# Graph network: node normalisation and products, edge segment sums, attention softmax

A Trainium2 kernel in raw Bass, and a series of changes to it. Each change is traced through the code, then its result is given.

The kernel runs in phases, and each phase starts with `fresh_semaphores`, which clears the semaphores and, where the phase asks for it, primes some of them with credits. `node_phase` walks G + 1 groups of P * NJ nodes through two-slot buffers: SP loads A, Y and X and stores results, gpsimd adds A and Y, and the vector engine computes statistics and normalises. The scalar engine takes square roots and applies activations, while the tensor engine transposes and multiplies through `psA` and `psB`. `pipelined` issues each engine's stages with a fixed lag in groups, with an unrolled start and end around a `Fori` over pairs of groups. Each hand-off in its loops is a semaphore count that grows with the group number, and most primed credits stand for buffers that are free at the start.

## The inputs

The reference program's inputs, by name, type and shape:

~~~text
x: float32 [50000, 128]
src: int32 [50000]
dst: int32 [50000]
edge_attr_64: float32 [50000, 64]
edge_weight: float32 [50000]
node_vec: float32 [50000]
L0_gnn_W0: float32 [128, 128]
L0_gnn_b0: float32 [128]
L0_gnn_W1: float32 [128, 128]
L0_gnn_b1: float32 [128]
L0_gnn_W2: float32 [128, 128]
L0_gnn_b2: float32 [128]
L0_gnn_g0: float32 [128]
L0_gnn_be0: float32 [128]
L0_gnn_g1: float32 [128]
L0_gnn_be1: float32 [128]
L1_gnn_Wt: float32 [1, 64]
L1_gnn_bt: float32 [64]
L1_gnn_Wq1: float32 [128, 128]
L1_gnn_bq1: float32 [128]
L1_gnn_Wk1: float32 [128, 128]
L1_gnn_bk1: float32 [128]
L1_gnn_Wv1: float32 [128, 128]
L1_gnn_bv1: float32 [128]
L1_gnn_We1: float32 [128, 128]
L1_gnn_Wskip1: float32 [128, 128]
L1_gnn_bskip1: float32 [128]
L1_gnn_Wq2: float32 [128, 128]
L1_gnn_bq2: float32 [128]
L1_gnn_Wk2: float32 [128, 128]
L1_gnn_bk2: float32 [128]
L1_gnn_Wv2: float32 [128, 128]
L1_gnn_bv2: float32 [128]
L1_gnn_We2: float32 [128, 128]
L1_gnn_Wskip2: float32 [128, 128]
L1_gnn_bskip2: float32 [128]
~~~

## The kernel

This version passes the check below. Parts that the changes do not touch are left out, as marked.

~~~python
import math
from contextlib import ExitStack
import concourse.bass as bass
from concourse import mybir
F32 = mybir.dt.float32
I32 = mybir.dt.int32
U32 = mybir.dt.uint32
ALU = mybir.AluOpType
ACT = mybir.ActivationFunctionType
AX = mybir.AxisListType
P = 128
NJ = 8
EG = 7
HALF = NJ // 2
BANK = 512
HEADS = 4
EPS = 1e-5
W0COLS = 132
BIG = 1.0e38
NO_NODE = 65536
MAGIC = 1.5 * 2.0 ** 23
TWO_PI_HI = 6.28125
TWO_PI_LO = 2.0 * math.pi - TWO_PI_HI
class Steps:
    def __init__(self, sem, per_group):
        self.sem, self.per_group = sem, per_group
    def start(self, g):
        self.g, self.k = g, 0
    def mark(self, ins):
        ins.then_inc(self.sem, 1)
        self.k += 1
    def wait(self, eng):
        eng.wait_ge(self.sem, self.g * self.per_group + self.k)
    def end(self):
        assert self.k == self.per_group, (self.k, self.per_group)
class State:
    pass
def fresh_semaphores(nc, st, names, primed=None, gpsimd_dma=()):
    assert len(names) <= len(st.pool)
    nc.gpsimd.sem_clear(range(st.pool[0].num, st.pool[-1].num + 1))
    sems = dict(zip(names, st.pool))
    for name, credit in (primed or {}).items():
        nc.gpsimd.sem_inc(sems[name], credit)
    nc.all_engine_barrier()
    for name in gpsimd_dma:
        sems[name] = st.ctx.enter_context(nc.semaphore(f"{name}_{st.phase}"))
    return sems
def setup_phase(nc, st, a):
    N, E, EC, NR = st.N, st.E, st.EC, st.NR
    full = E // EC
    rest = E - full * EC
    s = fresh_semaphores(nc, st, ["fill", "load", "load2", "zero", "step", "diag", "bc", "diag2", "tri", "msgpad"])
    with ExitStack() as ctx:
        sb = lambda n, sh, d=F32: ctx.enter_context(nc.sbuf_tensor(n, sh, d))
        dst_i = sb("dst_i", [P, EC], I32)
        zeros = sb("zeros", [P, EC * W0COLS // 8])
# ... lines 57 to 63 left out
        n_w = 0
        @block.gpsimd
        def _(pool):
            nc.gpsimd.memset(zeros[:, :], 0.0).then_inc(s["fill"], 1)
            nc.gpsimd.memset(st.src_i[:, :], 0).then_inc(s["fill"], 1)
            nc.gpsimd.memset(dst_i[:, :], NO_NODE).then_inc(s["fill"], 1)
            nc.gpsimd.memset(next_i[:, :], NO_NODE + 1).then_inc(s["fill"], 1)
            nc.gpsimd.memset(st.ew[:, :], 0.0).then_inc(s["fill"], 1)
            nc.gpsimd.memset(st.nv[:, :], 0.0).then_inc(s["fill"], 1)
            nc.gpsimd.memset(st.ident[:, :], 0.0).then_inc(s["fill"], 1)
            nc.gpsimd.memset(st.tri[:, :], 1.0).then_inc(s["fill"], 1)
            nc.gpsimd.memset(st.ones[:, :], 1.0).then_inc(s["fill"], 1)
            nc.gpsimd.memset(st.eps[:, :], EPS).then_inc(s["fill"], 1)
            nc.gpsimd.memset(st.half_pi[:, :], math.pi / 2).then_inc(s["fill"], 1)
            pool.wait_ge(s["fill"], 11)
            nc.gpsimd.affine_select(out=st.ident[:, :], in_=st.ident[:, :], compare_op=ALU.not_equal, fill=1.0,
                                    base=0, pattern=[[-1, P]], channel_multiplier=1).then_inc(s["tri"], 1)
            nc.gpsimd.affine_select(out=st.tri[:, :], in_=st.tri[:, :], compare_op=ALU.is_gt, fill=0.0,
                                    base=0, pattern=[[1, P]], channel_multiplier=-1).then_inc(s["tri"], 1)
        @block.sync
        def _(sp):
# ... lines 85 to 98 left out
            TD = st.TD
# ... lines 100 to 125 left out
        def _(act):
            act.dma_start(st.msg[0:E, :].rearrange("(p r) d -> p (r d)", p=16),
                          a["edge_attr_64"].rearrange("(p r) d -> p (r d)", p=16),
                          max_dma_last_dim=32768).then_inc(s["msgpad"], 16)
            act.wait_ge(s["fill"], 11)
            pad = (P * EC - E) * st.MD // 16
            act.dma_start(st.msg[E:P * EC, :].rearrange("(p r) d -> p (r d)", p=16),
                          zeros[0:16, 0:pad]).then_inc(s["msgpad"], 16)
            n = 0
            for table, width in ((st.agg0, W0COLS), (st.agg, P)):
                view = table.rearrange("(p r) d -> p (r d)", p=P)
                piece = EC * width // 8
                for k in range(8):
                    act.dma_start(view[:, k * piece:(k + 1) * piece], zeros[:, 0:piece]).then_inc(s["zero"], 16)
                    n += 1
            act.wait_ge(s["zero"], 16 * n)
            act.wait_ge(s["msgpad"], 32)
        @block.vector
        def _(dve):
            chain = Steps(s["step"], 99)
            chain.start(0)
            def link(ins):
                chain.mark(ins)
                chain.wait(dve)
            dve.wait_ge(s["load2"], 16 * 9)
# ... lines 151 to 165 left out
            link(nc.vector.tensor_scalar(st.penn[:, :], st.contn[:, :], BIG, -BIG, ALU.mult, ALU.add))
            first, last = st.dstf[:, 0:1], st.dstf[:, EC - 1:EC]
            link(nc.vector.tensor_scalar(st.in_first[:, :], st.dstf[:, :], first, None, ALU.is_equal))
            link(nc.vector.tensor_scalar(st.in_last[:, :], st.dstf[:, :], last, None, ALU.is_equal))
            link(nc.vector.tensor_tensor(ends[:, 0:1], first, last, ALU.not_equal))
            link(nc.vector.tensor_scalar(st.two_ended[:, :], ends[:, 0:1], 1.0, None, ALU.mult))
            link(nc.vector.tensor_tensor(ends[:, 1:2], ends[:, 0:1], lastf[:, EC - 1:EC], ALU.max))
            link(nc.vector.tensor_scalar(ends[:, 2:3], ends[:, 1:2], -float(NO_NODE), float(NO_NODE),
                                         ALU.mult, ALU.add))
            link(nc.vector.tensor_tensor(ends[:, 3:4], ends[:, 2:3], first, ALU.add))
            link(nc.vector.tensor_copy(st.carry_to[:, :], ends[:, 3:4]))
            link(nc.vector.tensor_copy(st.carry_from[:, :], first))
            dve.wait_ge(s["tri"], 2)
            link(nc.vector.tensor_scalar(diag[:, 0, :], st.ident[:, :], first, None, ALU.mult))
            chain.mark(nc.vector.tensor_scalar(diag[:, 1, :], st.ident[:, :], last, None, ALU.mult))
            dve.sem_inc(s["diag2"], 1)
            chain.wait(dve)
            nc.vector.memset(ends[:, 0:1], 0.0).then_inc(s["diag"], 1)
            dve.wait_ge(s["bc"], 1)
            for m, (row, col) in enumerate(((0, first), (1, first), (0, last), (1, last))):
                link(nc.vector.tensor_scalar(st.same[:, m, :], st.psA[:, 0, row * P:(row + 1) * P], col, None,
                                             ALU.is_equal))
            link(nc.vector.tensor_tensor(st.carry[:, :], st.same[:, 2, :], st.tri[:, :], ALU.mult))
            link(nc.vector.tensor_scalar(st.pen_same[:, :, :], st.same[:, :, :], BIG, -BIG, ALU.mult, ALU.add))
        @block.tensor
        def _(pe):
            pe.wait_ge(s["diag"], 1)
            nc.tensor.matmul(st.psA[:, 0, 0:P], st.ones[:, :], diag[:, 0, :], start=True, stop=True)
            nc.tensor.matmul(st.psA[:, 0, P:2 * P], st.ones[:, :], diag[:, 1, :],
                             start=True, stop=True).then_inc(s["bc"], 1)
def pipelined(eng, groups, stages, hi=None):
    deepest = max(lag for _, lag in stages)
    lo = -(-deepest // 2)
    hi = groups // 2 if hi is None else hi
    def step(k):
        for body, lag in stages:
            if 0 <= k - lag < groups:
                body(k - lag, (k - lag) % 2, (k - lag) // 2)
    for k in range(2 * lo):
        step(k)
    with eng.Fori(lo, hi) as pair:
        for c in range(2):
            for body, lag in stages:
                d = (c - lag) // 2
                body(2 * pair + (c - lag), (c - lag) % 2, pair + d if d else pair)
    for k in range(2 * hi, groups + deepest):
        step(k)
def node_phase(nc, st, kind, agg=None, add=None, resid=None, bias=None, w=None, wide=None, affine=None,
               stores=(), final=None, first_table=False):
    N, NR, G = st.N, st.NR, st.NGROUPS - 1
    norm = kind in ("first", "deg", "sage")
    sage = kind in ("deg", "sage")
    has_z = kind != "first"
    nload = (agg is not None) + (add is not None) + (resid is not None)
    wide_n = wide is not None
    units = NJ if wide_n else NJ // HALF
    ocols = BANK if wide_n else (W0COLS if first_table else P)
    names = ["loaded0", "loaded1", "z_ready", "step", "stats", "std", "normed", "tposed", "h_ready", "y_done",
             "y_out", "nv_put", "stored0", "stored1", "z_out", "z_stored0", "z_stored1", "ones",
             "fence", "o_free", "z_free", "taken", "step_b"]
    nst = len(stores)
    primed = dict(z_ready=2, normed=2 * NJ, tposed=2 * NJ, h_ready=4, y_done=2 * units, y_out=4,
                  o_free=2, z_free=2, taken=2)
    s = fresh_semaphores(nc, st, names, primed)
    loaded = (s["loaded0"], s["loaded1"])
    stored = (s["stored0"], s["stored1"])
    z_stored = (s["z_stored0"], s["z_stored1"])
    acols = W0COLS if kind == "deg" else P
    ycols = W0COLS if kind == "deg" else P
    grouped = lambda t: t.rearrange("(g p j) d -> p g j d", p=P, j=NJ)
    with ExitStack() as ctx:
        sb = lambda n, sh, d=F32: ctx.enter_context(nc.sbuf_tensor(f"{n}_{st.phase}", sh, d))
        A = sb("A", [P, 2, NJ, acols]) if agg is not None else None
        Y = sb("Y", [P, 2, NJ, ycols]) if add is not None else None
        X = sb("X", [P, 2, NJ, P]) if resid is not None else None
        Z = sb("Z", [P, 2, NJ, P]) if has_z else X
        S = sb("S", [P, 2, NJ, P]) if sage else Z
        nrm = sb("nrm", [P, 2, NJ, P]) if norm else Z
        bn = sb("bn", [P, 2, NJ, 6])
        mv = sb("mv", [P, 2, NJ, 2])
        std = sb("std", [P, 2, NJ])
        rstd = sb("rstd", [P, 2, NJ])
        deg1 = sb("deg1", [P, 2, NJ])
        inv = sb("inv", [P, 2, NJ])
        hT = sb("hT", [P, 2, NJ * P]) if kind != "final" else None
        O = sb("O", [P, 2, NJ, ocols]) if kind != "final" else None
        psA, psB = st.psA, st.psB
        block = ctx.enter_context(nc.Block())
        def load(sp, g, slot, tail):
            for tile, table in ((A, agg), (Y, add), (X, resid)):
                if tile is None:
                    continue
                if table.shape[0] == N and tail:
                    src = table[G * P * NJ:N, :].rearrange("(p j) d -> p j d", j=NJ)
                    sp.dma_start(tile[0:st.TAILP, slot, :, :], src).then_inc(loaded[slot], 16)
                else:
                    src = grouped(table[0:G * P * NJ, :]) if table.shape[0] == N else grouped(table)
                    sp.dma_start(tile[:, slot:slot + 1, :, :].rearrange("p g j d -> p g (j d)"),
                                 src[:, bass.ds(g, 1), :, :].rearrange("p g j d -> p g (j d)")
                                 ).then_inc(loaded[slot], 16)
        def consumed(sp, g):
            if norm:
                sp.wait_ge(s["normed"], g * NJ + NJ + 2 * NJ)
            elif kind == "final":
                sp.wait_ge(s["z_out"], g + 1)
            else:
                sp.wait_ge(s["z_ready"], g + 3)
        @block.sync
        def _(sp):
            def z_out(g, slot, i):
                sp.wait_ge(s["z_out"], g + 1)
                if final.shape[0] == N and isinstance(g, int) and g == G:
                    sp.dma_start(final[G * P * NJ:N, :].rearrange("(p j) d -> p j d", j=NJ),
                                 Z[0:st.TAILP, slot, :, :]).then_inc(z_stored[slot], 16)
                else:
                    dst = grouped(final[0:G * P * NJ, :]) if final.shape[0] == N else grouped(final)
                    sp.dma_start(dst[:, bass.ds(g, 1), :, :].rearrange("p g j d -> p g (j d)"),
                                 Z[:, slot:slot + 1, :, :].rearrange("p g j d -> p g (j d)")
                                 ).then_inc(z_stored[slot], 16)
            def z_retire(g, slot, i):
                sp.wait_ge(z_stored[slot], 16 * (i + 1))
                sp.sem_inc(s["z_free"], 1)
            def load_next(g, slot, i):
                if isinstance(g, int) and g + 2 > G:
                    return
                consumed(sp, g)
                load(sp, g + 2, slot, isinstance(g, int) and g + 2 == G)
            def y_out(g, slot, i):
                sp.wait_ge(s["y_out"], (g + 1) * units + 4)
                if first_table:
                    sp.wait_ge(s["nv_put"], g + 1)
                for table, lo, hi in stores:
                    sp.dma_start(grouped(table)[:, bass.ds(g, 1), :, :].rearrange("p g j d -> p (g j) d"),
                                 O[:, slot, :, lo:hi]).then_inc(stored[slot], 16)
            def y_retire(g, slot, i):
                sp.wait_ge(stored[slot], 16 * nst * (i + 1))
                sp.sem_inc(s["o_free"], 1)
            load(sp, 0, 0, False)
            load(sp, 1, 1, False)
            stages = [(z_out, 0), (z_retire, 1)] if final is not None else []
            stages.append((load_next, 0))
            if nst:
                stages += [(y_out, 2), (y_retire, 3)]
            pipelined(sp, G + 1, stages, hi=(G - 2) // 2)
        if has_z:
            @block.gpsimd
            def _(pool):
                def body(g, slot, i):
                    pool.wait_ge(loaded[slot], 16 * nload * (i + 1))
                    if sage:
                        pool.wait_ge(s["taken"], g + 1)
                    elif kind == "conv":
                        pool.wait_ge(s["tposed"], g * NJ + NJ)
                    else:
                        pool.wait_ge(s["z_free"], g + 1)
                    nc.gpsimd.tensor_tensor(S[:, slot, :, :], A[:, slot, :, 0:P], Y[:, slot, :, 0:P],
                                            ALU.add).then_inc(s["z_ready"], 1)
                pipelined(pool, G + 1, [(body, 0)])
        @block.vector
        def _(dve):
            if first_table:
                for slot in range(2):
                    nc.vector.memset(O[:, slot, :, P + 1:W0COLS], 1.0).then_inc(s["ones"], 1)
                dve.wait_ge(s["ones"], 2)
            chain = Steps(s["step"], (3 if kind == "deg" else 0) + (1 if sage else 0)
                          + (2 * NJ - 1 if norm else 0))
            chain_b = Steps(s["step_b"], 1)
            bcast = lambda ap: ap.unsqueeze(2).broadcast_to([P, NJ, P])
            def statistics(g, slot, i):
                chain.start(g)
                z = Z[:, slot, :, :]
                if has_z:
                    dve.wait_ge(s["z_ready"], g + 3)
                if kind in ("first", "deg", "final"):
                    dve.wait_ge(loaded[slot], 16 * nload * (i + 1))
                if kind == "deg":
                    chain.mark(nc.vector.tensor_scalar(deg1[:, slot, :], A[:, slot, :, P + 1], 1.0, None, ALU.add))
                    chain.wait(dve)
                    chain.mark(nc.vector.reciprocal(inv[:, slot, :], deg1[:, slot, :]))
                    chain.wait(dve)
                    chain.mark(nc.vector.tensor_scalar(st.inv[:, bass.ds(g * NJ, NJ)], inv[:, slot, :], 1.0, None,
                                                       ALU.mult))
                    chain.wait(dve)
                if sage:
                    if final is not None:
                        dve.wait_ge(s["z_free"], g + 1)
                    nc.vector.tensor_tensor(z, S[:, slot, :, :], bcast(st.inv[:, bass.ds(g * NJ, NJ)]),
                                            ALU.mult).then_inc(s["taken"], 1)
                    dve.wait_ge(s["taken"], g + 3)
                    chain.mark(nc.vector.tensor_tensor(
                        z, z, st.b0[:, bias, :].unsqueeze(1).broadcast_to([P, NJ, P]), ALU.add))
                    chain.wait(dve)
                if resid is not None and kind != "first":
                    dve.wait_ge(loaded[slot], 16 * nload * (i + 1))
                    nc.vector.tensor_tensor(z, z, X[:, slot, :, :], ALU.add).then_inc(s["z_out"], 1)
                    dve.wait_ge(s["z_out"], g + 1)
                if norm:
                    for j in range(NJ):
                        chain.mark(nc.vector.bn_stats(bn[:, slot, j, :], Z[:, slot, j, :]))
                    chain.wait(dve)
                    dve.sem_inc(s["fence"], 1)
                    for j in range(NJ):
                        ins = nc.vector.bn_aggr(mv[:, slot, j, :], bn[:, slot, j, :])
                        if j < NJ - 1:
                            chain.mark(ins)
                    ins.then_inc(s["stats"], 1)
                    chain.wait(dve)
                chain.end()
            def normalise(g, slot, i):
                chain_b.start(g)
                dve.wait_ge(s["std"], g + 1)
                chain_b.mark(nc.vector.reciprocal(rstd[:, slot, :], std[:, slot, :]))
                chain_b.wait(dve)
                dve.wait_ge(s["tposed"], g * NJ + NJ)
                for j in range(NJ):
                    nc.vector.tensor_scalar(nrm[:, slot, j, :], Z[:, slot, j, :], mv[:, slot, j, 0:1],
                                            rstd[:, slot, j:j + 1], ALU.subtract,
                                            ALU.mult).then_inc(s["normed"], 1)
            def products_out(g, slot, i):
                dve.wait_ge(s["o_free"], g + 1)
                for u in range(units):
# ... lines 387 to 389 left out
            def node_vec_out(g, slot, i):
                dve.wait_ge(s["o_free"], g + 1)
                nc.vector.tensor_scalar(O[:, slot, :, P], st.nv[:, bass.ds(g * NJ, NJ)], 1.0, None,
                                        ALU.mult).then_inc(s["nv_put"], 1)
            stages = [(statistics, 0)] if norm or kind == "final" else []
            if norm:
                stages.append((normalise, 1))
            if first_table:
                stages.append((node_vec_out, 2))
            if wide_n:
                stages.append((products_out, 2 if norm else 0))
            pipelined(dve, G + 1, stages)
        if kind == "final":
            return
        @block.scalar
        def _(act):
            def deviation(g, slot, i):
                act.wait_ge(s["stats"], g + 1)
                act.activation(std[:, slot, :], mv[:, slot, :, 1], ACT.Sqrt,
                               bias=st.eps[:, 0:1]).then_inc(s["std"], 1)
            def features(g, slot, i):
                for half in range(2):
                    act.wait_ge(s["tposed"], g * NJ + (half + 1) * HALF + 2 * NJ)
                    act.wait_ge(s["y_done"], g * units + units)
                    out = hT[:, slot, half * BANK:(half + 1) * BANK]
                    src = psA[:, 2 * slot + half, :]
                    if kind == "conv":
                        ins = act.activation(out, src, ACT.Copy)
                    elif affine is None:
                        ins = act.activation(out, src, ACT.Relu)
                    else:
                        ins = act.activation(out, src, ACT.Relu, scale=st.gb[:, affine:affine + 1],
                                             bias=st.gb[:, affine + 1:affine + 2])
                    ins.then_inc(s["h_ready"], 1)
            def products_out(g, slot, i):
                act.wait_ge(s["o_free"], g + 1)
                for u in range(units):
                    act.wait_ge(s["y_done"], g * units + u + 1 + 2 * units)
                    act.activation(O[:, slot, HALF * u:HALF * (u + 1), 0:P],
                                   psB[:, 2 * slot + u, :].rearrange("p (j d) -> p j d", d=P),
                                   ACT.Copy).then_inc(s["y_out"], 1)
            stages = [(deviation, 0), (features, 1)] if norm else [(features, 0)]
            if not wide_n:
                stages.append((products_out, 2))
            pipelined(act, G + 1, stages)
        @block.tensor
        def _(pe):
            def transposes(g, slot, i):
                if norm:
                    pe.wait_ge(s["normed"], g * NJ + NJ + 2 * NJ)
                else:
                    pe.wait_ge(s["z_ready"], g + 3)
                pe.wait_ge(s["h_ready"], g * 2 + 2)
                for j in range(NJ):
                    nc.tensor.transpose(psA[:, 2 * slot + j // HALF, (j % HALF) * P:(j % HALF + 1) * P],
                                        nrm[:, slot, j, :], st.ident[:, :]).then_inc(s["tposed"], 1)
            def products(g, slot, i):
                for u in range(units):
                    if u % (units // 2) == 0:
                        pe.wait_ge(s["h_ready"], g * 2 + u // (units // 2) + 1 + 4)
                    pe.wait_ge(s["y_out"], g * units + u + 1)
                    if wide_n:
                        ins = nc.tensor.matmul(psB[:, u % 4, :], hT[:, slot, u * P:(u + 1) * P],
                                               st.w4[:, wide, :], start=True, stop=True)
                    else:
                        for j in range(HALF):
                            t = u * HALF + j
                            ins = nc.tensor.matmul(psB[:, 2 * slot + u, j * P:(j + 1) * P],
                                                   hT[:, slot, t * P:(t + 1) * P], st.w[w][:, :],
                                                   start=True, stop=True)
                    ins.then_inc(s["y_done"], 1)
            pipelined(pe, G + 1, [(transposes, 0), (products, 1)])
def edge_groups(eng, total, body):
    with eng.Fori(0, total // 2) as i:
        for slot in range(2):
            body(2 * i + slot, slot, i)
def segment_sum_phase(nc, st, table, cols, agg, embed=False, take_rel=False, weighted=None):
    EC, NG = st.EC, st.EC // EG
    TD, MD = st.TD, st.MD
    names = ["idx_copied", "sidx_copied", "fence", "summed", "rel", "start",
             "msg0", "msg1", "step", "ang", "tenc", "tposed", "eat", "e_done", "e_out", "e_st0", "e_st1",
             "v0", "v1", "weighted", "tail",
             "sums_free", "eb_free"]
    primed = dict(summed=2 * EG, sums_free=2, rel=2, weighted=2, tenc=2, ang=2, tposed=2 * EG,
                  eat=4, e_done=8, e_out=4, eb_free=2)
    s = fresh_semaphores(nc, st, names, primed, gpsimd_dma=("rows0", "rows1", "scat0", "scat1"))
    rows_in, scat = (s["rows0"], s["rows1"]), (s["scat0"], s["scat1"])
    msg_in, e_st, v_in = (s["msg0"], s["msg1"]), (s["e_st0"], s["e_st1"]), (s["v0"], s["v1"])
    with ExitStack() as ctx:
        sb = lambda n, sh, d=F32: ctx.enter_context(nc.sbuf_tensor(f"{n}_{st.phase}", sh, d))
# ... lines 480 to 483 left out
        V = sb("V", [P, 2, EG, P]) if weighted else None
        if embed:
            EA = sb("EA", [P, 2, EG, TD + MD])
# ... lines 487 to 489 left out
            EB = sb("EB", [P, 2, EG, 2 * P])
        psA, psB = st.psA, st.psB
        block = ctx.enter_context(nc.Block())
        @block.gpsimd
        def _(pool):
            def gathers(g, slot):
                pool.wait_ge(s["summed"], EG * g + EG)
                if take_rel:
                    pool.wait_ge(s["rel"], g + 1)
                pool.sem_inc(s["fence"], 1)
                nc.gpsimd.tensor_copy(gidx[:, slot, :], st.src_i[:, bass.ds(g * EG, EG)]
                                      ).then_inc(s["idx_copied"], 1)
                pool.wait_ge(s["idx_copied"], g + 1)
                pool.sem_inc(s["fence"], 1)
                for j in range(EG):
                    nc.gpsimd.indirect_dma_start(rows[:, slot, j, :], None, table[:, :],
                                                 bass.IndirectOffsetOnAxis(gidx[:, slot, j:j + 1], 0)
                                                 ).then_inc(rows_in[slot], 16)
            def retire(slot, i):
                pool.wait_ge(scat[slot], 16 * EG * (i + 1))
                pool.sem_inc(s["sums_free"], 1)
            def scatters(g, slot, midway=None):
                nc.gpsimd.tensor_copy(sidx[:, slot, :], st.sidx_i[:, bass.ds(g * EG, EG)]
                                      ).then_inc(s["sidx_copied"], 1)
                pool.wait_ge(s["sidx_copied"], g + 1)
                pool.wait_ge(s["summed"], EG * g + EG + 2 * EG)
                pool.sem_inc(s["fence"], 1)
                for j in range(EG):
                    if j == 3 and midway is not None:
                        retire(*midway)
                    nc.gpsimd.indirect_dma_start(agg[:, :], bass.IndirectOffsetOnAxis(sidx[:, slot, j:j + 1], 0),
                                                 sums[:, slot, j, :], None, bounds_check=st.NR - 1,
                                                 oob_is_err=False).then_inc(scat[slot], 16)
            if weighted:
                scatters(0, 0)
                with pool.Fori(0, NG // 2 - 1) as i:
                    scatters(2 * i + 1, 1, midway=(0, i))
                    scatters(2 * i + 2, 0, midway=(1, i))
                scatters(NG - 1, 1, midway=(0, NG // 2 - 1))
            else:
                gathers(0, 0)
                gathers(1, 1)
                scatters(0, 0)
                with pool.Fori(0, NG // 2 - 1) as i:
                    gathers(2 * i + 2, 0)
                    retire(0, i)
                    scatters(2 * i + 1, 1)
                    gathers(2 * i + 3, 1)
                    retire(1, i)
                    scatters(2 * i + 2, 0)
                retire(0, NG // 2 - 1)
                scatters(NG - 1, 1)
            retire(1, NG // 2 - 1)
        @block.vector
        def _(dve):
            nc.vector.memset(sums[:, 1, EG - 1, :], 0.0).then_inc(s["start"], 1)
            dve.wait_ge(s["start"], 1)
            chain = Steps(s["step"], 6)
            def body(g, slot, i):
                if weighted:
                    dve.wait_ge(v_in[slot], 16 * (i + 1))
# ... lines 551 to 568 left out
                if embed:
# ... lines 570 to 589 left out
                    chain.end()
            edge_groups(dve, NG, body)
            dve.wait_ge(s["summed"], EG * NG + 2 * EG)
            nc.vector.tensor_copy(st.tail[:, 0:cols], sums[:, 1, EG - 1, :]).then_inc(s["tail"], 1)
        if weighted:
            @block.sync
            def _(sp):
                def body(g, slot, i):
                    sp.wait_ge(s["weighted"], g + 1)
                    sp.dma_start(V[:, slot, :, :],
                                 st.vj[:, bass.ds(g * EG, EG), :]).then_inc(v_in[slot], 16)
                edge_groups(sp, NG, body)
# ... lines 602 to 604 left out
        def _(sp):
            def load(g, slot):
                sp.dma_start(EA[:, slot, :, TD:TD + MD],
                             st.msg.rearrange("(p t) d -> p t d", p=P)[:, bass.ds(g * EG, EG), :]
                             ).then_inc(msg_in[slot], 16)
            def store(g, slot):
                sp.wait_ge(s["e_out"], 4 * g + 4 + 4)
                for c in range(2):
                    sp.dma_start(st.e[c][:, bass.ds(g * EG, EG), :],
                                 EB[:, slot, :, c * P:(c + 1) * P]).then_inc(e_st[slot], 16)
            def load_next_then_store(g, slot):
                sp.wait_ge(s["tposed"], EG * g + EG + 2 * EG)
                load(g + 2, slot)
                store(g, slot)
            def retire(slot, i):
                sp.wait_ge(e_st[slot], 32 * (i + 1))
                sp.sem_inc(s["eb_free"], 1)
            load(0, 0)
            load(1, 1)
            load_next_then_store(0, 0)
            with sp.Fori(0, NG // 2 - 2) as i:
                load_next_then_store(2 * i + 1, 1)
                retire(0, i)
                load_next_then_store(2 * i + 2, 0)
                retire(1, i)
            load_next_then_store(NG - 3, 1)
            retire(0, NG // 2 - 2)
            store(NG - 2, 0)
            retire(1, NG // 2 - 2)
            store(NG - 1, 1)
            retire(0, NG // 2 - 1)
            retire(1, NG // 2 - 1)
        @block.scalar
        def _(act):
            def body(g, slot, i):
                act.wait_ge(s["ang"], g + 3)
                act.wait_ge(s["tposed"], EG * g + EG)
                act.activation(EA[:, slot, :, 0:TD], ang[:, slot, :, :], ACT.Sin, scale=-1.0,
                               bias=st.half_pi[:, 0:1]).then_inc(s["tenc"], 1)
                for half in range(2):
                    n = (4 if half == 0 else EG - 4) * P
                    act.wait_ge(s["tposed"], EG * g + (4 if half == 0 else EG) + 2 * EG)
                    act.wait_ge(s["e_done"], 4 * g + 4)
                    act.activation(eaT[:, slot, half * BANK:half * BANK + n], psA[:, 2 * slot + half, 0:n],
                                   ACT.Copy).then_inc(s["eat"], 1)
                for b in range(4):
                    n = min(2, EG - 2 * b)
                    act.wait_ge(s["e_done"], 4 * g + b + 1 + 8)
                    act.wait_ge(s["eb_free"], g + 1)
                    act.activation(EB[:, slot, 2 * b:2 * b + n, :],
                                   psB[:, b, 0:n * 2 * P].rearrange("p (t d) -> p t d", d=2 * P),
                                   ACT.Copy).then_inc(s["e_out"], 1)
            edge_groups(act, NG, body)
        @block.tensor
        def _(pe):
            def body(g, slot, i):
                pe.wait_ge(s["tenc"], g + 3)
                pe.wait_ge(msg_in[slot], 16 * (i + 1))
                pe.wait_ge(s["eat"], 2 * g + 2)
                for j in range(EG):
                    nc.tensor.transpose(psA[:, 2 * slot + j // 4, (j % 4) * P:(j % 4 + 1) * P],
                                        EA[:, slot, j, :], st.ident[:, :]).then_inc(s["tposed"], 1)
                for b in range(4):
                    if b in (0, 2):
                        pe.wait_ge(s["eat"], 2 * g + b // 2 + 1 + 4)
                    pe.wait_ge(s["e_out"], 4 * g + b + 1)
                    for j in range(2 * b, min(2 * b + 2, EG)):
                        ins = nc.tensor.matmul(psB[:, b, (j % 2) * 2 * P:(j % 2 + 1) * 2 * P],
                                               eaT[:, slot, j * P:(j + 1) * P], st.we[:, :],
                                               start=True, stop=True)
                    ins.then_inc(s["e_done"], 1)
            edge_groups(pe, NG, body)
def carry_phase(nc, st, agg, cols):
    s = fresh_semaphores(nc, st, ["c", "sum"], gpsimd_dma=("got", "put"))
    with ExitStack() as ctx:
        row = ctx.enter_context(nc.sbuf_tensor(f"row_{st.phase}", [P, cols], F32))
        block = ctx.enter_context(nc.Block())
        @block.tensor
        def _(pe):
            nc.tensor.matmul(st.psA[:, 0, 0:cols], st.carry[:, :], st.tail[:, 0:cols],
                             start=True, stop=True).then_inc(s["c"], 1)
        @block.gpsimd
        def _(pool):
            nc.gpsimd.indirect_dma_start(row[:, :], None, agg[:, :],
                                         bass.IndirectOffsetOnAxis(st.carry_from[:, 0:1], 0)
                                         ).then_inc(s["got"], 16)
            pool.wait_ge(s["sum"], 1)
            nc.gpsimd.indirect_dma_start(agg[:, :], bass.IndirectOffsetOnAxis(st.carry_to[:, 0:1], 0),
                                         row[:, :], None, bounds_check=st.NR - 1,
                                         oob_is_err=False).then_inc(s["put"], 16)
            pool.wait_ge(s["put"], 16)
        @block.vector
        def _(dve):
            dve.wait_ge(s["c"], 1)
            dve.wait_ge(s["got"], 16)
            nc.vector.tensor_tensor(row[:, :], row[:, :], st.psA[:, 0, 0:cols], ALU.add).then_inc(s["sum"], 1)
def score_phase(nc, st, conv):
    EC, NG = st.EC, st.EC // EG
# ... lines 703 to 707 left out
    with ExitStack() as ctx:
        sb = lambda n, sh, d=F32: ctx.enter_context(nc.sbuf_tensor(f"{n}_{st.phase}", sh, d))
        idx = sb("idx", [P, 2, 2, EG], I32)
        KV = sb("KV", [P, 2, EG, 2 * P])
        Q = sb("Q", [P, 2, EG, P])
        Eb = sb("Eb", [P, 2, EG, P])
        V = sb("V", [P, 2, EG, P])
# ... lines 715 to 717 left out
        def _(pool):
            def body(g, slot, i):
                pool.wait_ge(s["scored"], g + 1)
                pool.sem_inc(s["fence"], 1)
                for side, index in ((0, st.src_i), (1, st.qidx_i)):
                    nc.gpsimd.tensor_copy(idx[:, slot, side, :], index[:, bass.ds(g * EG, EG)]
                                          ).then_inc(s["idx_copied"], 1)
                pool.wait_ge(s["idx_copied"], 2 * g + 2)
                pool.sem_inc(s["fence"], 1)
                for j in range(EG):
                    nc.gpsimd.indirect_dma_start(KV[:, slot, j, :], None, st.kv[:, :],
                                                 bass.IndirectOffsetOnAxis(idx[:, slot, 0, j:j + 1], 0)
                                                 ).then_inc(got[slot], 16)
                    nc.gpsimd.indirect_dma_start(Q[:, slot, j, :], None, st.q[:, :],
                                                 bass.IndirectOffsetOnAxis(idx[:, slot, 1, j:j + 1], 0)
                                                 ).then_inc(got[slot], 16)
            edge_groups(pool, NG, body)
        @block.sync
        def _(sp):
            def load(g, slot):
                sp.dma_start(Eb[:, slot, :, :], st.e[conv][:, bass.ds(g * EG, EG), :]).then_inc(e_in[slot], 16)
            def store(g, slot):
                sp.wait_ge(s["v_ready"], g + 3)
                sp.dma_start(st.vj[:, bass.ds(g * EG, EG), :], V[:, slot, :, :]).then_inc(v_st[slot], 16)
            def store_then_load(g, slot):
                store(g, slot)
                sp.wait_ge(s["scored"], g + 3)
                load(g + 2, slot)
            def retire(slot, i):
                sp.wait_ge(v_st[slot], 16 * (i + 1))
                sp.sem_inc(s["v_free"], 1)
            load(0, 0)
            load(1, 1)
            store_then_load(0, 0)
            with sp.Fori(0, NG // 2 - 2) as i:
                store_then_load(2 * i + 1, 1)
                retire(0, i)
                store_then_load(2 * i + 2, 0)
                retire(1, i)
            store_then_load(NG - 3, 1)
            retire(0, NG // 2 - 2)
            store(NG - 2, 0)
            retire(1, NG // 2 - 2)
            store(NG - 1, 1)
            retire(0, NG // 2 - 1)
            retire(1, NG // 2 - 1)
        @block.vector
        def _(dve):
            chain = Steps(s["step"], 3)
            def body(g, slot, i):
                chain.start(g)
                dve.wait_ge(got[slot], 32 * EG * (i + 1))
                dve.wait_ge(e_in[slot], 16 * (i + 1))
                dve.wait_ge(s["v_free"], g + 1)
                nc.vector.tensor_tensor(V[:, slot, :, :], KV[:, slot, :, P:2 * P], Eb[:, slot, :, :],
                                        ALU.add).then_inc(s["v_ready"], 1)
                k = KV[:, slot, :, 0:P]
                chain.mark(nc.vector.tensor_tensor(k, k, Eb[:, slot, :, :], ALU.add))
                chain.wait(dve)
                chain.mark(nc.vector.tensor_tensor(Q[:, slot, :, :], k, Q[:, slot, :, :], ALU.mult))
                chain.wait(dve)
                chain.mark(nc.vector.tensor_reduce(
                    dots[:, slot, :], Q[:, slot, :, :].rearrange("p t (h c) -> p (t h) c", h=HEADS),
                    AX.X, ALU.add))
                chain.wait(dve)
                nc.vector.tensor_scalar(st.alpha[:, :, bass.ds(g * EG, EG)].rearrange("p h t -> p t h"),
                                        dots[:, slot, :].rearrange("p (t h) -> p t h", h=HEADS), scale, None,
                                        ALU.mult).then_inc(s["scored"], 1)
                chain.end()
            edge_groups(dve, NG, body)
def softmax_phase(nc, st):
    EC = st.EC
    s = fresh_semaphores(nc, st, ["step", "d", "m", "e", "x", "t", "u"])
    H = HEADS
    with ExitStack() as ctx:
        sb = lambda n, sh, d=F32: ctx.enter_context(nc.sbuf_tensor(f"{n}_{st.phase}", sh, d))
# ... lines 794 to 805 left out
        def _(dve):
            chain = Steps(s["step"], 999)
            chain.start(0)
            def link(ins):
                chain.mark(ins)
                chain.wait(dve)
# ... lines 812 to 868 left out
        def _(act):
            act.wait_ge(s["x"], 1)
            act.activation(st.alpha[:, :, :], st.alpha[:, :, :], ACT.Exp).then_inc(s["e"], 1)
        @block.tensor
        def _(pe):
            pe.wait_ge(s["d"], 1)
            for side in range(2):
                for h in range(H):
                    ins = nc.tensor.matmul(st.psA[:, side, h * P:(h + 1) * P], st.ones[:, :],
                                           diag[:, side * H + h, :], start=True, stop=True)
            ins.then_inc(s["m"], 1)
            pe.wait_ge(s["t"], 1)
            for side in range(2):
                for other in range(2):
                    mask = st.same[:, 2 * other + side, :]
                    ins = nc.tensor.matmul(st.psB[:, 0, side * H:(side + 1) * H], mask,
                                           part[:, other * H:(other + 1) * H],
                                           start=(other == 0), stop=(other == 1))
            ins.then_inc(s["u"], 1)
def build(nc, a, out):
    st = State()
# ... lines 890 to 900 left out
    EC, NR, N = st.EC, st.NR, st.N
    dram = lambda n, sh: nc.dram_tensor(n, sh, F32, kind="Internal").ap()
# ... lines 903 to 911 left out
    with ExitStack() as ctx:
        sb = lambda n, sh, d=F32: ctx.enter_context(nc.sbuf_tensor(n, sh, d))
# ... lines 914 to 932 left out
        st.psA = ctx.enter_context(nc.psum_tensor("psA", [P, 4, BANK], F32))
        st.psB = ctx.enter_context(nc.psum_tensor("psB", [P, 4, BANK], F32))
        st.pool = [ctx.enter_context(nc.semaphore(f"phase_sem{i}")) for i in range(28)]
# ... lines 936 to 961 left out
_INS = ["x", "src", "dst", "edge_attr_64", "edge_weight", "node_vec",
# ... lines 963 to 967 left out
def kernel(**inputs):
# ... lines 969 to 974 left out
    for name in _INS:
        arr = _np.ascontiguousarray(inputs[name])
        arrays[f"in_{name}"] = arr
        args[name] = nc.dram_tensor(f"in_{name}", arr.shape, _mybir.dt.from_np(arr.dtype), kind="ExternalInput").ap()
    out = nc.dram_tensor("out_0", inputs["x"].shape, F32, kind="ExternalOutput").ap()
# ... lines 980 to 983 left out
~~~

## The check

Each version is built for the chip and then run in the instruction-level simulator with its race detector on. The run must end, and the outputs must be finite and agree with the reference within bounds. A version can fail by a data race (a PSUM bank conflict among them), a semaphore race, a deadlock, NaN or inf, wrong values, a read of memory that it has not written, or a refusal by the build. The simulator fills memory that was never written with NaN and refuses most reads of bytes that still belong to an earlier tile.

## Change 1, to the kernel above

~~~diff
--- before.py
+++ after.py
@@ -215,7 +215,6 @@
     N, NR, G = st.N, st.NR, st.NGROUPS - 1
     norm = kind in ("first", "deg", "sage")
     sage = kind in ("deg", "sage")
-    has_z = kind != "first"
     nload = (agg is not None) + (add is not None) + (resid is not None)
     wide_n = wide is not None
     units = NJ if wide_n else NJ // HALF
@@ -238,7 +237,7 @@
         A = sb("A", [P, 2, NJ, acols]) if agg is not None else None
         Y = sb("Y", [P, 2, NJ, ycols]) if add is not None else None
         X = sb("X", [P, 2, NJ, P]) if resid is not None else None
-        Z = sb("Z", [P, 2, NJ, P]) if has_z else X
+        Z = sb("Z", [P, 2, NJ, P])
         S = sb("S", [P, 2, NJ, P]) if sage else Z
         nrm = sb("nrm", [P, 2, NJ, P]) if norm else Z
         bn = sb("bn", [P, 2, NJ, 6])
@@ -307,20 +306,25 @@
             if nst:
                 stages += [(y_out, 2), (y_retire, 3)]
             pipelined(sp, G + 1, stages, hi=(G - 2) // 2)
-        if has_z:
-            @block.gpsimd
-            def _(pool):
-                def body(g, slot, i):
-                    pool.wait_ge(loaded[slot], 16 * nload * (i + 1))
-                    if sage:
-                        pool.wait_ge(s["taken"], g + 1)
-                    elif kind == "conv":
-                        pool.wait_ge(s["tposed"], g * NJ + NJ)
-                    else:
-                        pool.wait_ge(s["z_free"], g + 1)
-                    nc.gpsimd.tensor_tensor(S[:, slot, :, :], A[:, slot, :, 0:P], Y[:, slot, :, 0:P],
-                                            ALU.add).then_inc(s["z_ready"], 1)
-                pipelined(pool, G + 1, [(body, 0)])
+        @block.gpsimd
+        def _(pool):
+            def body(g, slot, i):
+                pool.wait_ge(loaded[slot], 16 * nload * (i + 1))
+                if sage:
+                    pool.wait_ge(s["taken"], g + 1)
+                elif kind == "conv":
+                    pool.wait_ge(s["tposed"], g * NJ + NJ)
+                elif kind == "first":
+                    pool.wait_ge(s["normed"], g * NJ + NJ)
+                else:
+                    pool.wait_ge(s["z_free"], g + 1)
+                if kind == "first":
+                    pool.sem_inc(s["fence"], 1)
+                    ins = nc.gpsimd.tensor_copy(Z[:, slot, :, :], X[:, slot, :, :])
+                else:
+                    ins = nc.gpsimd.tensor_tensor(S[:, slot, :, :], A[:, slot, :, 0:P], Y[:, slot, :, 0:P], ALU.add)
+                ins.then_inc(s["z_ready"], 1)
+            pipelined(pool, G + 1, [(body, 0)])
         @block.vector
         def _(dve):
             if first_table:
@@ -334,9 +338,8 @@
             def statistics(g, slot, i):
                 chain.start(g)
                 z = Z[:, slot, :, :]
-                if has_z:
-                    dve.wait_ge(s["z_ready"], g + 3)
-                if kind in ("first", "deg", "final"):
+                dve.wait_ge(s["z_ready"], g + 3)
+                if kind in ("deg", "final"):
                     dve.wait_ge(loaded[slot], 16 * nload * (i + 1))
                 if kind == "deg":
                     chain.mark(nc.vector.tensor_scalar(deg1[:, slot, :], A[:, slot, :, P + 1], 1.0, None, ALU.add))
@@ -347,6 +350,7 @@
                                                        ALU.mult))
                     chain.wait(dve)
                 if sage:
+                    dve.wait_ge(s["normed"], g * NJ + NJ)
                     if final is not None:
                         dve.wait_ge(s["z_free"], g + 1)
                     nc.vector.tensor_tensor(z, S[:, slot, :, :], bcast(st.inv[:, bass.ds(g * NJ, NJ)]),
~~~

The change gives the "first" kind its own Z, filled from X by a gpsimd tensor_copy that signals z_ready, and adds a wait on normed before the sage kinds' write of Z. Two things are to be checked: whether each write of a Z slot comes after normalise has read that slot's previous group, and whether every new wait on normed or z_ready can be met by increments already due.

In the "first" kind only the vector engine reads Z: `bn_stats` in statistics, and the eight `tensor_scalar` calls of normalise, each of which raises normed by one. normed is primed with 2 * NJ = 16. The gpsimd wait for g * NJ + NJ = 8g + 8 therefore takes in all eight increments of every group up to g - 2, the last owner of the slot, and normalise(g - 2) follows that group's `bn_stats` through stats and std. The sage wait uses the same count ahead of the multiply. X is reloaded only after normed reaches 8g + 24, which lies behind the copy through z_ready.

At step k the vector stream issues statistics(k), then normalise(k - 1). Before statistics(g) it has issued normalise(0) to normalise(g - 2), worth 16 + 8(g - 1) = 8g + 8; groups 0 and 1 live on the credit. z_ready starts at 2 and now gains one per group in every kind, so g + 3 arrives with group g. normalise(g - 2) needs std of its own group and transposes up to group g - 4, and nothing of group g.

Verdict: it passes the check.

Result: the version passed the check.

## Change 2, on top of change 1

This one passes the check and is taken as given; a later change starts from it.

~~~diff
--- before.py
+++ after.py
@@ -263,10 +263,10 @@
                                  src[:, bass.ds(g, 1), :, :].rearrange("p g j d -> p g (j d)")
                                  ).then_inc(loaded[slot], 16)
         def consumed(sp, g):
-            if norm:
-                sp.wait_ge(s["normed"], g * NJ + NJ + 2 * NJ)
-            elif kind == "final":
+            if final is not None:
                 sp.wait_ge(s["z_out"], g + 1)
+            elif sage:
+                sp.wait_ge(s["taken"], g + 3)
             else:
                 sp.wait_ge(s["z_ready"], g + 3)
         @block.sync
~~~

## Change 3, on top of change 2

~~~diff
--- before.py
+++ after.py
@@ -350,7 +350,6 @@
                                                        ALU.mult))
                     chain.wait(dve)
                 if sage:
-                    dve.wait_ge(s["normed"], g * NJ + NJ)
                     if final is not None:
                         dve.wait_ge(s["z_free"], g + 1)
                     nc.vector.tensor_tensor(z, S[:, slot, :, :], bcast(st.inv[:, bass.ds(g * NJ, NJ)]),
~~~

The change removes the vector engine's wait on normed that stood before the sage kinds' multiply from S into Z. Two things are to be checked: whether some remaining wait orders normalise's reads of a Z slot before statistics overwrites that slot two groups later, and whether the waits in consumed, load_next and the gpsimd body carry that ordering through loaded and z_ready.

In the "sage" kind the vector stream runs statistics(1), normalise(0), statistics(2). normalise(0) reads slot 0 of Z in eight `tensor_scalar` calls, which raise only normed. Its own `chain_b.wait(dve)` covers the reciprocal in front of them. statistics(2) then writes slot 0 of Z with the multiply from S, and no vector line before that write waits on normed any more. In "deg" the `chain.wait(dve)` after deg1 comes between and covers those reads; "sage" has no such step.

`consumed` for group 0 waits for z_out at 1 where final is given, otherwise for taken at 3. Both are raised in statistics(0), ahead of `bn_stats`. The load of group 2, the gpsimd add and z_ready at 5 inherit no more than that. z_free at 3 comes from z_retire(0), which follows z_out at 2 and so reaches only into statistics(1). Every path stops short of normalise(0)'s reads, and the write of Z is a data race. The Trainium skill's PSUM page gives VectorE a strict FIFO queue, so a chip starts these reads first; the detector still requires a semaphore.

Verdict: it fails with a data race.

Result: the version failed with a data race.

~~~text
RaceCondition: Single-core race (core 0)
WRITE(Z_7) without proper synchronization with prior op READ(Z_7) which is DVE instruction #4055, but this WRITE is only synchronized with DVE instructions through #4054.
Prior Instruction I-3351 : DVE TensorScalarPtr wait:S[phase_sem7]>=8 out=[dt.float32@nrm_7_set:[[2048, 128], [1, 128]]] in=[dt.float32@Z_7_set:[[2048, 128], [1, 128]], dt.float32@mv_7_set:[[32, 128], [1, 1]], dt.float32@rstd_7_set:[[16, 128], [1, 1]]] op0=AluOpType.subtract reverse0=False op1=AluOpType.mult reverse1=False apply_transpose=False is_tensor_scalar_addr=False is_scalar_tensor_tensor=False is_tensor_tensor_scan=False negate_second_output=False  update:S[phase_sem6]++1
[cut]
~~~

## Change 4, to the kernel above

~~~diff
--- before.py
+++ after.py
@@ -347,6 +347,7 @@
                                                        ALU.mult))
                     chain.wait(dve)
                 if sage:
+                    dve.wait_ge(s["normed"], g * NJ + NJ)
                     if final is not None:
                         dve.wait_ge(s["z_free"], g + 1)
                     nc.vector.tensor_tensor(z, S[:, slot, :, :], bcast(st.inv[:, bass.ds(g * NJ, NJ)]),
~~~

The change adds a vector-engine wait on normed, at g * NJ + NJ, before the sage kinds' multiply from S into Z. Two things are to be checked: whether the primed credit of 2 * NJ and the normalise calls issued earlier in the vector stream reach that count for every group, and whether the added wait leaves the cycle through taken, z_ready and z_free free of deadlock.

normed is primed with 2 * NJ = 16, and each normalise adds eight, one per `tensor_scalar`. The added wait asks for 8g + 8. Groups 0 and 1 ask for 8 and 16, which the credit covers. The vector stages begin with statistics at lag 0 and normalise at lag 1, in the unrolled steps and in the `Fori` alike, so normalise(0) to normalise(g - 2) are issued before statistics(g). They bring normed to 16 + 8(g - 1) = 8g + 8, exactly the count asked for.

For g of 2 or more, the slot's data comes from load_next(g - 2), whose `consumed` waits for normed at 8(g - 2) + 8 + 16 = 8g + 8. That load raises loaded, the gpsimd add waits on loaded and raises z_ready, and statistics(g) waits for z_ready at g + 3 before it comes to the new line. By then normed already stands at 8g + 8, so the wait holds nothing back. taken at g + 1 and z_free at g + 1 depend on group g - 2's multiply and store and on no later normalise, so no circle forms.

Verdict: it passes the check.

Result: the version passed the check.
